# A change to a kernel

A Trainium2 kernel in raw Bass. Each change is traced through the code before it is run; then its result is given, and at the end why.

## The inputs

From the reference program:

~~~python
kernel_name = 'mk_decoder_preln_d4_seqx_r8_669df8'
~~~

The reference program's inputs, by name, type and shape:

~~~text
x: float32 [8, 128, 256]
ctx_1024: float32 [8, 128, 128]
fside_BxSx2_0: float32 [8, 128, 2]
mask_BxS2_bf1: bool [8, 128]
L0_attn_Wq: float32 [256, 256]
L0_attn_bq: float32 [256]
L0_attn_Wk: float32 [256, 256]
L0_attn_bk: float32 [256]
L0_attn_Wv: float32 [256, 256]
L0_attn_bv: float32 [256]
L0_attn_Wp: float32 [256, 256]
L0_attn_bp: float32 [256]
L0_xattn_Wq: float32 [256, 256]
L0_xattn_Wkv: float32 [128, 512]
L0_xattn_Wout: float32 [256, 256]
L0_xattn_bout: float32 [256]
L0_ffn_gate_w: float32 [1024, 256]
L0_ffn_gate_b: float32 [1024]
L0_ffn_val_w: float32 [1024, 256]
L0_ffn_val_b: float32 [1024]
L0_ffn_out_w: float32 [256, 1024]
L0_ffn_out_b: float32 [256]
L1_attn_W_q: float32 [256, 256]
L1_attn_W_kv: float32 [256, 256]
L1_attn_W_o: float32 [256, 256]
L1_xattn_Wq: float32 [256, 2048]
L1_xattn_Wk: float32 [128, 2048]
L1_xattn_Wv: float32 [128, 2048]
L1_xattn_Wo: float32 [2048, 256]
L1_xattn_gq: float32 [128]
L1_xattn_gk: float32 [128]
L1_ffn_w_gate: float32 [256, 8]
L1_ffn_w1: float32 [8, 256, 512]
L1_ffn_w3: float32 [8, 256, 512]
L1_ffn_w2: float32 [8, 512, 256]
L2_attn_w_qkv: float32 [256, 768]
L2_attn_w_out: float32 [256, 256]
L2_attn_decay_param: float32 [16]
L2_xattn_Wq: float32 [256, 256]
L2_xattn_bq: float32 [256]
L2_xattn_Wk: float32 [128, 256]
L2_xattn_bk: float32 [256]
L2_xattn_Wv: float32 [128, 256]
L2_xattn_bv: float32 [256]
L2_xattn_Wkv_dca: float32 [128, 512]
L2_xattn_bkv_dca: float32 [512]
L2_xattn_qn_w: float32 [16]
L2_xattn_qn_b: float32 [16]
L2_xattn_kn_w: float32 [16]
L2_xattn_kn_b: float32 [16]
L2_xattn_kn_dca_w: float32 [16]
L2_xattn_kn_dca_b: float32 [16]
L2_xattn_Wo: float32 [256, 256]
L2_xattn_bo: float32 [256]
L2_ffn_W_base: float32 [256, 256]
L2_ffn_b_base: float32 [256]
L2_ffn_A_s: float32 [256, 16]
L2_ffn_B_s: float32 [16, 256]
L2_ffn_A_r: float32 [6, 256, 16]
L2_ffn_B_r: float32 [6, 16, 256]
L2_ffn_W_router: float32 [256, 6]
L2_ffn_b_router: float32 [6]
L3_attn_W_in: float32 [256, 8512]
L3_attn_conv_w: float32 [4352, 4]
L3_attn_conv_b: float32 [4352]
L3_attn_A: float32 [64]
L3_attn_D: float32 [64]
L3_attn_dt_bias: float32 [64]
L3_attn_norm_w: float32 [4096]
L3_attn_W_out: float32 [4096, 256]
L3_xattn_Wq: float32 [256, 2048]
L3_xattn_Wk: float32 [128, 1024]
L3_xattn_Wv: float32 [128, 1024]
L3_xattn_Wo: float32 [2048, 256]
L3_ffn_down_w: float32 [256, 128]
L3_ffn_down_b: float32 [128]
L3_ffn_up_w: float32 [128, 256]
L3_ffn_up_b: float32 [256]
L3_ffn_router_w: float32 [256, 8]
L3_ffn_router_b: float32 [8]
L3_ffn_shared_w1: float32 [128, 128]
L3_ffn_shared_b1: float32 [128]
L3_ffn_shared_w2: float32 [128, 128]
L3_ffn_shared_b2: float32 [128]
L3_ffn_core_w: float32 [256, 256]
L3_ffn_core_b: float32 [256]
L3_ffn_e0_w1: float32 [128, 128]
L3_ffn_e0_b1: float32 [128]
L3_ffn_e0_w2: float32 [128, 128]
L3_ffn_e0_b2: float32 [128]
L3_ffn_e1_w1: float32 [128, 256]
L3_ffn_e1_b1: float32 [256]
L3_ffn_e1_w2: float32 [256, 128]
L3_ffn_e1_b2: float32 [128]
L3_ffn_e2_w1: float32 [128, 384]
L3_ffn_e2_b1: float32 [384]
L3_ffn_e2_w2: float32 [384, 128]
L3_ffn_e2_b2: float32 [128]
L3_ffn_e3_w1: float32 [128, 512]
L3_ffn_e3_b1: float32 [512]
L3_ffn_e3_w2: float32 [512, 128]
L3_ffn_e3_b2: float32 [128]
L3_ffn_e4_w1: float32 [128, 128]
L3_ffn_e4_b1: float32 [128]
L3_ffn_e4_w2: float32 [128, 128]
L3_ffn_e4_b2: float32 [128]
L3_ffn_e5_w1: float32 [128, 256]
L3_ffn_e5_b1: float32 [256]
L3_ffn_e5_w2: float32 [256, 128]
L3_ffn_e5_b2: float32 [128]
L3_ffn_e6_w1: float32 [128, 384]
L3_ffn_e6_b1: float32 [384]
L3_ffn_e6_w2: float32 [384, 128]
L3_ffn_e6_b2: float32 [128]
L3_ffn_e7_w1: float32 [128, 512]
L3_ffn_e7_b1: float32 [512]
L3_ffn_e7_w2: float32 [512, 128]
L3_ffn_e7_b2: float32 [128]
~~~

## The kernel

This version passes the check below. Parts that the changes do not touch are left out, as marked.

~~~python
from contextlib import ExitStack
import numpy as np
import concourse.bass as bass
from concourse import mybir
P = 128
NB = 8
C = 256
KC = C // P
TOK = NB * P
HALF = TOK // 2
F32 = mybir.dt.float32
BF16 = mybir.dt.bfloat16
# ... lines 13 to 22 left out
        self.eng, self.sem, self.n = eng, sem, 0
# ... lines 24 to 32 left out
        self.k, self.nc, self.name, self.sems, self.before = k, k.nc, name, [], k.used
# ... lines 34 to 39 left out
    def sb(self, name, shape, dt=F32):
        return self.ctx.enter_context(self.nc.sbuf_tensor(f"{self.name}_{name}", shape, dt))
    def sem(self, name):
        s = self.nc.alloc_semaphore(f"{self.name}_{name}")
        self.sems.append(s)
        return s
# ... lines 46 to 59 left out
        arena, at = k.arena[n % 2], k.width[image] if image else 0
# ... lines 61 to 70 left out
        at, self.end = self.end, self.end + n
# ... lines 72 to 81 left out
    out, at = {}, 0
# ... lines 83 to 86 left out
class Norm:
    BY_ACT, BY_DVE = (0, 1, 2, 6), (3, 4, 5, 7)
    def __init__(self, k, st, halves=None, turned=True, busy=True, measured=True):
# ... lines 90 to 169 left out
    def idle(self, pe, n, width=HALF, bank=7):
# ... lines 171 to 200 left out
    st = k.stage
    if min(batches) == 0:
        st.s_measured, k.left = st.sem("rows_measured"), 0
# ... lines 204 to 212 left out
def over(ap, n):
    return ap.unsqueeze(1).to_broadcast([ap.shape[0], n, *ap.shape[1:]])
# ... lines 215 to 219 left out
        self.k, self.E = k, E
# ... lines 221 to 225 left out
        self.first, self.second = t("first", E), t("second", E)
        self.at, self.top1, self.top2 = t("at"), t("top1"), t("top2")
        self.s_logits, self.s_z, self.s_e = st.sem("logits_ready"), st.sem("z_ready"), st.sem("z_exp_ready")
# ... lines 229 to 239 left out
        nc, E = self.k.nc, self.E
# ... lines 241 to 248 left out
        nc, E, c = self.k.nc, self.E, self.k.c
# ... lines 250 to 266 left out
class SmallHeads:
    def __init__(self, k, st, hd, parts, scale, causal=False, turned=False):
        self.k, self.nc, self.hd, self.parts, self.scale = k, k.nc, hd, parts, scale
        self.causal, self.turned = causal, turned
        self.E, self.M = 32 // hd, len(parts)
# ... lines 272 to 340 left out
        at = m * C + (c * P if self.per == 1 else 0)
# ... lines 342 to 346 left out
    def values(self, pe, s):
        b = s // self.per
        for half in range(2):
            pe.wait_ge(self.s_exp, (8 - self.M) * s + (4, 8 - self.M)[half])
            c = half if self.per == 1 else s % 2
            for m in range(self.M):
                for bank, at, w in self.outputs(s, c, m):
                    for slot in (2 * half, 2 * half + 1):
                        e = slot % self.E
                        first = e == 0 and (w or self.per == 1)
# ... lines 357 to 401 left out
    def copy_max(self, act, s):
        act.wait_ge(self.s_mTp, s + 1)
        self.nc.scalar.activation(self.mT[:, :], self.bank(s + 1, 3)[:, 0:P], ACT.Copy).then_inc(self.s_mT, 1)
# ... lines 405 to 413 left out
    def copy_out(self, act, s):
# ... lines 415 to 417 left out
        if self.M == 1:
            self.nc.scalar.activation(od.rearrange("p a n -> p (a n)"), self.bank(s, 0)[:, 0:2 * self.n],
                                      ACT.Copy).then_inc(self.s_oread, 1)
# ... lines 421 to 427 left out
    def act(self, act):
# ... lines 429 to 441 left out
        if self.turned:
            for n in (0, 2):
                act.wait_ge(self.s_onp, n + 1)
                self.nc.scalar.activation(self.onq[:, n, :, :].rearrange("p j c -> p (j c)"), self.k.ps[n][:, :],
                                          ACT.Copy).then_inc(self.s_ona, 1)
    def tables(self, dve, sel):
        self.nc.vector.tensor_copy(self.sel[:, :, :], sel).then_inc(self.s_set, 1)
        self.nc.vector.memset(self.mx[:, :], 0.0).then_inc(self.s_set, 1)
        if self.causal:
            self.nc.vector.tensor_copy(self.identr[:, :], self.k.ident).then_inc(self.s_set, 1)
            for n, mask in enumerate(("causal", "causalT")):
                self.nc.vector.tensor_copy(self.later[:, n, :, :], over(self.k.c[mask], 4)).then_inc(self.s_set, 1)
# ... lines 454 to 479 left out
    def dve(self, dve, between=lambda: None):
# ... lines 481 to 494 left out
        for n in range(4):
            dve.wait_ge(self.s_y, n + 1)
            own = x[:, 2 * n:2 * n + 2, :].rearrange("p b n -> p (b n)")
# ... lines 498 to 518 left out
        at, made = self.uses.index(use), j
# ... lines 520 to 541 left out
THREE = ((0, 0), (0, 1), (1, 0))
# ... lines 543 to 550 left out
def halve(k, pool, src, high, low, s_high, n, s_low):
    zero = k.c["zero"].to_broadcast([P, src.shape[-1]])
    k.nc.gpsimd.tensor_tensor(high, src, zero, ALU.add).then_inc(s_high, 1)
    pool.wait_ge(s_high, n)
    k.nc.gpsimd.tensor_tensor(low, src, high.bitcast(F32), ALU.subtract).then_inc(s_low, 1)
class WideHeads:
    def __init__(self, k, st, turns, kT=None):
# ... lines 558 to 563 left out
        self.sum = st.sb("sum", [P, 2, 4])
        self.pT = st.sb("pT", [P, 2, HALF])
        self.oh, self.ol = (st.sb(f"oT_{n}", [P, 2, HALF], F32R) for n in ("high", "low"))
# ... lines 567 to 624 left out
    def copy_out(self, act, u, tag):
        nc, tr = self.nc, self.turns
        for h in range(2):
            act.wait_ge(self.s_oTp, u * 2 + h + 1)
            since(act, self.s_y, 2 * u - 1 + h)
            nc.scalar.activation(self.oh[:, h, :], tr.bank(("o" + tag, h))[:, :], ACT.Copy).then_inc(self.s_oh, 1)
    def low_out(self, dve, u, tag):
        for h in range(2):
            dve.wait_ge(self.s_oh, u * 2 + h + 1)
            self.nc.vector.tensor_tensor(self.ol[:, h, :], self.turns.bank(("o" + tag, h))[:, :],
                                         self.oh[:, h, :].bitcast(F32), ALU.subtract).then_inc(self.s_oT, 1)
    def scored(self, tr, tag, h):
        return tr.bank(("s" + tag, h))
    def dve_probs(self, dve, step, u, h):
# ... lines 639 to 642 left out
        nc.vector.tensor_tensor(p3, p3, along(self.sum[:, h, :], P), ALU.mult).then_inc(self.s_p, 1)
# ... lines 644 to 662 left out
def l0_attn(k):
    nc, x, xnT, ps = k.nc, k.x, k.xnT, k.ps
    H, hd = 16, 16
    with Stage(k, "L0a", k.now) as st:
# ... lines 667 to 678 left out
        with nc.Block() as block:
# ... lines 680 to 727 left out
            def _(dve):
# ... lines 729 to 740 left out
                def values_in():
                    dve.wait_ge(a.s_zero, 1)
                    for n in range(4):
                        dve.wait_ge(s_v, n + 1)
                        for j in range(2):
                            pv = ps[4 + n][:, j * C:(j + 1) * C].rearrange("p (c r f) -> p c r f", c=KC, f=32)
                            for e in range(2):
                                own = slice(e * hd, (e + 1) * hd)
# ... lines 749 to 760 left out
    nc, x, xnT, ctxT, ps = k.nc, k.x, k.xnT, k.ctxT, k.ps
# ... lines 762 to 905 left out
def l0_ffn(k):
    nc, x, xn, ps = k.nc, k.x, k.xn, k.ps
    NH = 8
    H = NH * P
    with Stage(k, "L0f", k.now) as st:
# ... lines 911 to 933 left out
        gh = st.sb("gamma_h", [P, NB])
# ... lines 935 to 948 left out
        with nc.Block() as block:
# ... lines 950 to 953 left out
            def _(pool):
                nc.gpsimd.memset(magic[:, 0:1], ROUND).then_inc(s_magic, 1)
                nc.gpsimd.memset(magic[:, 1:2], -ROUND).then_inc(s_magic, 1)
                nc.gpsimd.tensor_copy(identb[:, :], k.ident).then_inc(s_idb, 1)
# ... lines 958 to 1009 left out
            def _(act):
# ... lines 1011 to 1031 left out
                nc.scalar.activation(xiT[:, 0, :], bank16[4], ACT.Copy).then_inc(s_xia, 1)
# ... lines 1033 to 1035 left out
                for n in range(NB + 1):
                    silu(n + 1)
                    if n:
                        act.wait_ge(s_hT, n)
                        since(act, s_y, n - 2)
                        nc.scalar.activation(hiT[:, (n - 1) % 2, :], bank16[4 + (n - 1) % 2],
                                             ACT.Copy).then_inc(s_hTc, 1)
# ... lines 1043 to 1053 left out
            def _(dve):
# ... lines 1055 to 1104 left out
                for n in range(NB):
# ... lines 1106 to 1114 left out
                    own = slice(n, n + 1)
# ... lines 1116 to 1118 left out
                    nc.vector.tensor_scalar(hsc[:, own], rgh[:, own], 127.0, None, ALU.mult).then_inc(s_scale, 1)
# ... lines 1120 to 1125 left out
def l1_attn(k):
    nc, x, xnT, ps = k.nc, k.x, k.xnT, k.ps
# ... lines 1128 to 1130 left out
    with Stage(k, "L1a", k.now) as st:
# ... lines 1132 to 1153 left out
        with nc.Block() as block:
# ... lines 1155 to 1224 left out
            def _(act):
                ln.scalar(act)
                for n in range(4):
                    act.wait_ge(s_wf, n + 1)
                    nc.scalar.activation(wf[:, n % 2, n // 2, :], ps[n][:, 0:F], ACT.Copy).then_inc(s_wfc, 1)
                for n, (f0, f1) in enumerate(CH):
                    act.wait_ge(s_wf, 4 + n + 1)
                    nc.scalar.activation(gw[0:f1 - f0, n, :], ps[4 + n][0:f1 - f0, 0:C], ACT.Copy).then_inc(s_wfc, 1)
# ... lines 1233 to 1240 left out
                for b in range(NB):
# ... lines 1242 to 1246 left out
                    nc.scalar.activation(prT[0:F - 2 * P, b % 2, 2, :], ps[6 + b % 2][0:F - 2 * P, 2 * P:3 * P],
                                         ACT.Copy).then_inc(s_prTc, 1)
# ... lines 1249 to 1295 left out
def l1_xattn(k):
    nc, ctxT, ps = k.nc, k.ctxT, k.ps
# ... lines 1298 to 1302 left out
    with Stage(k, "L1x", k.now) as st:
# ... lines 1304 to 1316 left out
        xh, xl = (st.sb(f"xnT_{n}", [P, KC, TOK], F32R) for n in ("high", "low"))
        wh, wl = (st.sb(f"w_{n}", [P, 2, KC * P], F32R) for n in ("high", "low"))
        mh, ml = (st.sb(f"product_{n}", [P, C], F32R) for n in ("high", "low"))
# ... lines 1320 to 1332 left out
        with nc.Block() as block:
# ... lines 1334 to 1440 left out
            def _(act):
                ln.scalar(act)
                for h in range(2):
                    act.wait_ge(s_ctx, h + 1)
                    nc.scalar.activation(rows_ctx[:, 4 * h:4 * h + 4, :],
                                         ps[4 + h][:, :].rearrange("p (b t) -> p b t", b=4), ACT.Copy).then_inc(s_rows, 1)
                act.wait_ge(s_gain, 1)
                nc.scalar.preload_act_table_set("natural_log_exp_and_others")
                def head(act, j, s, i):
# ... lines 1450 to 1452 left out
                    if now:
                        for h in range(2):
# ... lines 1455 to 1458 left out
                            nc.scalar.activation(a.qT[:, s, t], tr.bank(("q", h))[:, :], ACT.Copy).then_inc(s_qread, 1)
                    if back2:
                        act.wait_ge(s_mp, j - 1)
                        nc.scalar.activation(mh[:, :], tr.bank(("m", 0))[:, 0:C], ACT.Copy).then_inc(s_mh, 1)
# ... lines 1463 to 1468 left out
                    if now:
                        for h in range(2):
                            act.wait_ge(s_k, j * 2 + h + 1)
                            nc.scalar.activation(kk[:, s, 4 * h:4 * h + 4, :],
                                                 tr.bank(("k", h))[:, :].rearrange("p (b t) -> p b t", b=4),
                                                 ACT.Copy).then_inc(s_kread, 1)
# ... lines 1475 to 1487 left out
            def _(dve):
# ... lines 1489 to 1493 left out
                def head(dve, j, s, i):
# ... lines 1495 to 1497 left out
                    if back2:
# ... lines 1499 to 1501 left out
                        nc.vector.tensor_tensor(ml[:, :], tr.bank(("m", 0))[:, 0:C], mh[:, :].bitcast(F32),
                                                ALU.subtract).then_inc(s_ml, 1)
# ... lines 1504 to 1539 left out
def l1_ffn(k):
    nc, x, xn, xnT, ps = k.nc, k.x, k.xn, k.xnT, k.ps
    E, NI, NT = 8, 4, TILES
    I = NI * P
# ... lines 1544 to 1546 left out
    with Stage(k, "L1f", k.now) as st:
# ... lines 1548 to 1552 left out
        h, y = st.sb("hidden", [P, 2, I]), st.sb("y", [P, 3, C])
# ... lines 1554 to 1556 left out
        at, chosen = st.sb("row_in_expert", [P, NB, E]), st.sb("row_if_chosen", [P, 2, NB, E])
# ... lines 1558 to 1575 left out
        with nc.Block() as block:
# ... lines 1577 to 1622 left out
            def _(pe):
# ... lines 1624 to 1646 left out
                def hidden(t, first):
                    pe.wait_ge(s_xTc, t + 1)
                    if t < E:
                        pe.wait_ge(s_we[t], 16)
                    if t >= 2:
                        pe.wait_ge(s_h, t - 1)
                    for m, sem in enumerate((s_g, s_u)):
                        for kc in range(KC):
                            mm = nc.tensor.matmul(ps[2 * (t % 2) + m][:, :], rowsT[:, t % 2, kc, :],
                                                  experts[:, bass.ds(first + (m * KC + kc) * I, I)], start=(kc == 0),
                                                  stop=(kc == KC - 1))
                        mm.then_inc(sem, 1)
# ... lines 1659 to 1674 left out
                first = {}
# ... lines 1676 to 1687 left out
            def _(act):
                ln.scalar(act)
                ln.read(act)
                nc.scalar.activation(full[:, 0, :, 0:C], xn[:, :, :], ACT.Copy).then_inc(s_full, 1)
# ... lines 1692 to 1694 left out
                nc.scalar.activation(full[:, 1, :, 0:C], xn[:, :, :], ACT.Copy).then_inc(s_full, 1)
                nc.scalar.preload_act_table(ACT.Silu)
                for t in range(NT + 1):
# ... lines 1698 to 1702 left out
                    if t:
# ... lines 1704 to 1706 left out
                        nc.scalar.activation(hT[:, (t - 1) % 2, :, :].rearrange("p n t -> p (n t)"), ps[4][:, :],
                                             ACT.Copy).then_inc(s_hTc, 1)
                nc.scalar.preload_act_table(ACT.Sqrt)
            @block.vector
            def _(dve):
# ... lines 1712 to 1716 left out
                nc.vector.tensor_tensor(r.eq[:, :, :], r.first[:, :, :], r.second[:, :, :], ALU.add).then_inc(s_both, 1)
# ... lines 1718 to 1740 left out
                for t in range(-1, NT + 1):
# ... lines 1742 to 1748 left out
                    if t + 1 < NT:
# ... lines 1750 to 1756 left out
                        own, src = (t + 1) % 5, rows_in[:, (t + 1) % 3, :]
                        nc.vector.tensor_copy(gate[:, own:own + 1], src[:, C + 1:C + 2])
                        nc.vector.tensor_copy(token[:, own:own + 1], src[:, C:C + 1]).then_inc(s_meta, 1)
                    if t >= 1:
# ... lines 1761 to 1764 left out
                        own = (t - 1) % 5
# ... lines 1766 to 1770 left out
    nc, x, xnT, ps = k.nc, k.x, k.xnT, k.ps
# ... lines 1772 to 1912 left out
def l2_xattn(k):
    nc, x, xnT, ctxT, ps = k.nc, k.x, k.xnT, k.ctxT, k.ps
    H, hd, MAIN = 16, 16, P - 16
    with Stage(k, "L2x", k.now) as st:
# ... lines 1917 to 1932 left out
        with nc.Block() as block:
# ... lines 1934 to 1973 left out
            def _(act):
# ... lines 1975 to 1990 left out
                for half in range(2):
                    for m in range(2):
                        for c in range(KC):
                            act.wait_ge(s_t, 4 * half + 2 * m + c + 1)
                            bank = ps[4 + 2 * m + c][:, :].rearrange("p (b t) -> p b t", b=4)
                            own = slice(half * HALF, (half + 1) * HALF)
# ... lines 1997 to 2008 left out
            def _(dve):
# ... lines 2010 to 2012 left out
                for b in range(NB):
# ... lines 2014 to 2019 left out
                    nc.vector.tensor_tensor(h3, h3, along(mean[:, b, :], hd), ALU.subtract).then_inc(s_cent, 1)
# ... lines 2021 to 2048 left out
def l2_ffn(k):
    nc, x, xnT, ps = k.nc, k.x, k.xnT, k.ps
    E, R = 6, 16
    A = R + E * R
    with Stage(k, "L2f", k.now) as st:
# ... lines 2054 to 2065 left out
        with nc.Block() as block:
# ... lines 2067 to 2100 left out
            def _(act):
                ln.scalar(act)
                r.exponent(act)
                for half in range(2):
                    act.wait_ge(s_hT, half + 1)
                    nc.scalar.activation(hT[0:A, half * HALF:(half + 1) * HALF], ps[4 + half][0:A, :],
                                         ACT.Copy).then_inc(s_hTc, 1)
# ... lines 2108 to 2135 left out
def l3_attn(k):
    nc, x, xnT, ps = k.nc, k.x, k.xnT, k.ps
# ... lines 2138 to 2141 left out
    with Stage(k, "L3a", k.now) as st:
# ... lines 2143 to 2146 left out
        xh, xl = (st.sb(f"xnT_{n}", [P, KC, TOK], F32R) for n in ("high", "low"))
        wh, wl = (st.sb(f"w_{n}", [P, 2, 2 * KC * P], F32R) for n in ("high", "low"))
        wz, wx = ([[t[:, s, m * KC * P:(m + 1) * KC * P].rearrange("p (k n) -> p k n", k=KC) for t in (wh, wl)]
                   for s in range(2)] for m in range(2))
        at = 2 * KC * P + C
# ... lines 2152 to 2183 left out
        S = {n: st.sem(n) for n in (
            "dt_psum", "zdt", "abs_dt", "exp_dt", "exp1_dt", "log_dt", "bc_psum", "bc_first", "bc_conv",
            "bc_ready", "cb_psum", "cb_ready", "da_ready", "z_psum", "x_psum", "z_read", "x_scaled", "x_read",
            "x_conv", "x_ready", "xt_psum", "xt_read", "diff_psum", "diff_read", "dec_ready",
            "y_psum", "y_read", "y_ready", "pair_small", "wo_ready", "out_done", "sq_ready", "sq_added",
            "ms_psum", "zero_set", "dve_step", "d_ready", "x_high", "x_low", "w_high",
# ... lines 2190 to 2214 left out
        with nc.Block() as block:
# ... lines 2216 to 2226 left out
            def _(pe):
# ... lines 2228 to 2308 left out
                def pair(pe, j, s, i):
                    first = is_first(j)
# ... lines 2311 to 2321 left out
                    for at_d, (name, wm, sem) in enumerate((("x", wx[s], "x_psum"), ("z", wz[s], "z_psum"))):
# ... lines 2323 to 2364 left out
            def _(act):
                ln.scalar(act)
                ln.done(act)
                nc.scalar.activation(xh[:, :, :], xnT[:, :, :], ACT.Copy).then_inc(S["x_high"], 1)
# ... lines 2369 to 2385 left out
                def sums(n):
                    t = slice(n * HALF, (n + 1) * HALF)
                    act.wait_ge(S["cs_psum"], n + 1)
                    nc.scalar.activation(csh[:, t], ps[n][:, :], ACT.Copy).then_inc(S["cs_copy"], 1)
# ... lines 2390 to 2412 left out
                def pair(act, j, s, i):
                    first = is_first(j)
# ... lines 2415 to 2454 left out
            def _(dve):
# ... lines 2456 to 2458 left out
                nc.vector.tensor_copy(identr[:, :], k.ident).then_inc(S["mask_set"], 1)
                nc.vector.tensor_copy(later[:, :, :], over(k.c["causalT"], 4)).then_inc(S["mask_set"], 1)
                dve.wait_ge(S["x_high"], 1)
                nc.vector.tensor_tensor(xl[:, :, :], xnT[:, :, :], xh[:, :, :].bitcast(F32),
                                        ALU.subtract).then_inc(S["x_low"], 1)
                dve.wait_ge(s_w, 16)
                dve.wait_ge(S["dt_psum"], 1)
                nc.vector.tensor_tensor(zdt[:, :, :], ps[0][:, :].rearrange("p (b h) -> p b h", b=NB),
                                        over(w["dt_bias"], NB), ALU.add).then_inc(S["zdt"], 1)
# ... lines 2468 to 2474 left out
                nc.vector.tensor_tensor(da[:, :, :], dt[:, :, :], over(w["A"], NB), ALU.mult).then_inc(S["da_ready"], 1)
# ... lines 2476 to 2530 left out
                def pair(dve, j, s, i):
                    first = is_first(j)
# ... lines 2533 to 2576 left out
            def _(pool):
# ... lines 2578 to 2584 left out
                def steps(pool, i):
# ... lines 2586 to 2590 left out
                    nc.gpsimd.tensor_tensor(lrow[:, :, :], over(csn[:, dp, :].rearrange("p a t -> p (a t)"), 2),
                                            along(rows[:, 5:7], P), ALU.mult)
                    nc.gpsimd.tensor_tensor(rrow[:, :, :], over(csr[:, dp, :].rearrange("p a t -> p (a t)"), 4),
# ... lines 2594 to 2603 left out
                def pair(pool, j, s, i):
# ... lines 2605 to 2609 left out
                    w2 = slot[s][:, 0:2 * KC * P]
                    nc.gpsimd.tensor_tensor(wh[:, s, :], w2, k.c["zero"].to_broadcast([P, 2 * KC * P]),
                                            ALU.add).then_inc(S["w_high"], 1)
                    pool.wait_ge(S["w_high"], j + 1)
                    nc.gpsimd.tensor_tensor(wl[:, s, :], w2, wh[:, s, :].bitcast(F32),
                                            ALU.subtract).then_inc(S["w_split"], 1)
                    if not early(j):
                        pool.wait_ge(S["xt_read"], j * 2 - 2)
                    hs = slice(j * 2, j * 2 + 2) if isinstance(j, int) else bass.ds(j * 2, 2)
# ... lines 2619 to 2638 left out
def l3_xattn(k):
    nc, ctxT, ps = k.nc, k.ctxT, k.ps
# ... lines 2641 to 2645 left out
    with Stage(k, "L3x", k.now) as st:
# ... lines 2647 to 2653 left out
        xh, xl = (st.sb(f"xnT_{n}", [P, KC, TOK], F32R) for n in ("high", "low"))
        ctxm = st.sb("ctx_kept", [P, NB, P])
        mh, ml = (st.sb(f"products_{n}", [P, 2, 2 * C], F32R) for n in ("high", "low"))
# ... lines 2657 to 2665 left out
        with nc.Block() as block:
# ... lines 2667 to 2677 left out
            def _(pool):
# ... lines 2679 to 2682 left out
                for h in range(2):
                    t = slice(h * HALF, (h + 1) * HALF)
                    nc.gpsimd.tensor_scalar(neg[:, t], neg[:, t], 1.0, BIG, ALU.subtract, ALU.mult).then_inc(s_mask, 1)
            @block.tensor
            def _(pe):
# ... lines 2688 to 2696 left out
                for h in range(2):
                    for b in range(4):
                        mm = nc.tensor.transpose(ps[4 + h][:, b * P:(b + 1) * P],
                                                 ctxT[:, (4 * h + b) * P:(4 * h + b + 1) * P], k.ident)
# ... lines 2701 to 2703 left out
                def head(pe, j, s, i):
                    at = j if isinstance(j, int) else None
                    now, back, back2 = (at is None or 0 <= at - n < H for n in range(3))
                    if now:
                        pe.wait_ge(s_ml, j + 1)
                        for h in range(2):
                            tr.free(pe, j, ("q", h))
                            for kc in range(KC):
                                for n, (m, r) in enumerate(THREE):
# ... lines 2713 to 2737 left out
                ln.idle(pe, 2)
            @block.scalar
            def _(act):
                def first_high():
                    act.wait_ge(s_mp, 1)
                    nc.scalar.activation(mh[:, 0, :], ps[6][:, :], ACT.Copy).then_inc(s_mh, 1)
                ln.scalar(act, first_high)
                nc.scalar.preload_act_table(ACT.Exp)
                def head(act, j, s, i):
                    at = j if isinstance(j, int) else None
                    now, back, back2 = (at is None or 0 <= at - n < H for n in range(3))
                    if now:
                        for h in range(2):
                            act.wait_ge(s_q, j * 2 + h + 1)
                            since(act, a.s_s, j * 2 - 2)
                            nc.scalar.activation(a.qT[:, s, h * HALF:(h + 1) * HALF], tr.bank(("q", h))[:, :],
                                                 ACT.Copy).then_inc(s_qread, 1)
                    if now or back:
                        act.wait_ge(s_mp, j + 2)
                        nc.scalar.activation(mh[:, 1 - s, :], ps[7][:, :], ACT.Copy).then_inc(s_mh, 1)
# ... lines 2758 to 2764 left out
            def _(dve):
                def first_low():
                    dve.wait_ge(s_mh, 1)
                    nc.vector.tensor_tensor(ml[:, 0, :], ps[6][:, :], mh[:, 0, :].bitcast(F32),
                                            ALU.subtract).then_inc(s_ml, 1)
# ... lines 2770 to 2778 left out
                def head(dve, j, s, i):
# ... lines 2780 to 2785 left out
                    if now or back:
                        dve.wait_ge(s_mh, j + 2)
                        nc.vector.tensor_tensor(ml[:, 1 - s, :], ps[7][:, :], mh[:, 1 - s, :].bitcast(F32),
                                                ALU.subtract).then_inc(s_ml, 1)
# ... lines 2790 to 2807 left out
def l3_ffn(k):
    nc, x, xnT, ps = k.nc, k.x, k.xnT, k.ps
    HID = [1, 2, 3, 4, 1, 2, 3, 4]
# ... lines 2811 to 2816 stand in the diff
        down, rout, core = (w[n].rearrange("p (k n) -> p k n", k=KC) for n in ("down", "router", "core"))
        w1 = w["w1"].rearrange("p (c n) -> p c n", c=NCH + 1)
# ... lines 2819 to 2824 stand in the diff
        u0 = st.sb("u0", [P, NCH])
        u0e = st.sb("u0_by_expert", [P, NCH, E])
        d = st.sb("idle_out", [E, P])
        gates = st.sb("gates", [P, NB, E + 1])
        idle = st.sb("idle_weights", [P, NB, E])
        idleT = st.sb("idle_weightsT", [E, TOK])
        b2sum = st.sb("b2_sum", [P, P])
        gdiff, gexp, g1, g2 = (st.sb(n, [P, NB]) for n in ("gdiff", "gexp", "g1", "g2"))
        acc = st.sb("acc", [P, NB, P])
        accT = st.sb("accT", [P, TOK])
        r = Router(k, st, E, ps[7])
# ... lines 2836 to 2847 stand in the diff
                for c in range(sizes[e]):
                    for half in range(2):
                        yield e, c, half, n
                        n += 1
        ln = Norm(k, st)
        with nc.Block() as block:
# ... lines 2854 to 2860 left out
            def _(pool):
                nc.gpsimd.memset(u0e[:, :, :], 0.0).then_inc(s_bias, 1)
                pool.wait_ge(s_w, 16)
                ln.read(pool)
                add_bias(nc, x, w["up_b"], s_bias)
                pool.wait_ge(s_bias, 2)
                add_bias(nc, x, w["core_b"], s_bias)
                pool.wait_ge(s_u0, 1)
# ... lines 2869 to 2874 stand in the diff
                pe.wait_ge(s_w, 16)
                for half in range(2):
                    for kc in range(KC):
                        mm = nc.tensor.matmul(ps[half][:, :], down[:, kc, :], xnT[:, kc, half * HALF:(half + 1) * HALF],
                                              start=(kc == 0), stop=(kc == KC - 1))
                    mm.then_inc(s_h, 1)
                r.matmuls(rout)
# ... lines 2882 to 2915 stand in the diff
                        bank = ps[4 + 2 * (e % 2) + half]
                        for j in range(4):
                            b = 4 * half + j
                            for c in range(sizes[e]):
                                mm = nc.tensor.matmul(bank[:, j * P:(j + 1) * P], u[:, e % 2, c, b * P:(b + 1) * P],
# ... lines 2921 to 2930 stand in the diff
                        pe.wait_ge(s_yr, 2 * E + b // 4 + 1)
                        pe.wait_ge(s_u, done[E + 1])
                    mm = nc.tensor.transpose(ps[b // 4][:, (b % 4) * P:(b % 4 + 1) * P], acc[:, b, :], k.ident)
                    if b % 4 == 3:
# ... lines 2935 to 2946 left out
            def _(act):
                ln.scalar(act)
                act.wait_ge(s_w, 16)
                nc.scalar.activation(u0[:, :], b1[:, 0:NCH], ACT.Gelu).then_inc(s_u0, 1)
# ... lines 2951 to 2953 left out
                                         bias=w["down_b"]).then_inc(s_hc, 1)
                for half in range(2):
                    act.wait_ge(s_hc, half + 1)
                    nc.scalar.activation(gh[:, half * HALF:(half + 1) * HALF], hb[:, half, :],
# ... lines 2958 to 2970 stand in the diff
                    act.wait_ge(s_at, half + 1)
                    nc.scalar.activation(accT[:, half * HALF:(half + 1) * HALF], ps[half][:, :],
                                         ACT.Copy).then_inc(s_atc, 1)
            @block.vector
            def _(dve):
# ... lines 2976 to 2979 left out
                step(nc.vector.tensor_tensor(r.z[:, :, :], r.logits, over(w["b_router"], NB), ALU.add))
                step(nc.vector.tensor_tensor(r.z[:, :, :], r.z[:, :, :], over(k.c["cost"], NB), ALU.subtract))
                r.softmax(dve, step)
                r.top_two(step)
                nc.vector.tensor_tensor(gdiff[:, :], r.top2[:, :], r.top1[:, :], ALU.subtract).then_inc(s_gd, 1)
# ... lines 2985 to 2988 left out
                step(nc.vector.memset(gates[:, :, E:E + 1], 0.1))
                step(nc.vector.tensor_tensor(r.first[:, :, :], r.first[:, :, :], along(g1[:, :], E), ALU.mult))
                step(nc.vector.tensor_tensor(r.second[:, :, :], r.second[:, :, :], along(g2[:, :], E), ALU.mult))
                step(nc.vector.tensor_tensor(gates[:, :, 0:E], r.first[:, :, :], r.second[:, :, :], ALU.add))
# ... lines 2993 to 3021 stand in the diff
                    dve.wait_ge(s_o, n + 1)
                    nc.vector.tensor_tensor(x[:, 2 * n:2 * n + 2, :], x[:, 2 * n:2 * n + 2, :],
                                            ps[4 + n][:, :].rearrange("p (b n) -> p b n", b=2),
                                            ALU.add).then_inc(s_x, 1)
# ... lines 3026 to 3029 left out
def program(nc, dram, parts, width, out):
    k = K()
    k.nc, k.dram, k.parts, k.width, k.out = nc, dram, parts, width, out
    with ExitStack() as ctx:
        k.ps = [ctx.enter_context(nc.psum_tensor(f"bank{i}", [P, HALF], F32)) for i in range(8)]
# ... lines 3035 to 3040 left out
        k.ident = k.c["ident"]
# ... lines 3042 to 3063 left out
        for n, stage in enumerate(STAGES):
# ... lines 3065 to 3082 left out
def constants():
    i = np.arange(P)
    c = {"ident": np.eye(P), "ln_eps": np.full((P, 1), 1e-5), "ones": np.ones((P, P)), "zero": np.zeros((P, 1)), "triu": (i[:, None] <= i[None, :]) * 1.0,
# ... lines 3086 to 3102 left out
def head_ones(hd, key_parts=np.ones((P, 1), np.float32)):
    own = (np.arange(32)[None, :] // hd == np.arange(32 // hd)[:, None]).astype(np.float32)
    return (key_parts[:, :, None, None] * own[None, None]).reshape(P, -1)
def selectors(key_parts=np.ones((P, 1), np.float32)):
    M = key_parts.shape[1]
    row = np.arange(P)[:, None, None] % 32 - M * np.arange(4)[None, :, None]
    return sum(-1.0 * (row == m) * key_parts[None, None, :, m] for m in range(M)).astype(np.float32).reshape(P, -1)
def of_halves(i, what):
    q, main, dca = (np.tile(np.asarray(i[f"L2_xattn_{n}_{what}"]), 8)[:, None] for n in ("qn", "kn", "kn_dca"))
    own, zero = own_rows(16) > 0, np.zeros((), np.float32)
    return np.concatenate([q] + [np.where(own[:, e:e + 1], n, zero) for e in range(2) for n in (main, dca)], 1)
def images(i):
# ... lines 3115 to 3171 left out
    p3 = {n: [np.asarray(i[f"L3_ffn_{e}_{n}"]) for e in experts] for n in ("w1", "b1", "w2", "b2")}
    w1 = np.concatenate(p3["w1"], 1)
    im["const"]["cost"] = each(np.float32(1e-7) * np.array([2 * 128 * h for h in (128, 256, 384, 512) * 2], np.float32))
    im["L3f"] = {"down": rows(i["L3_ffn_down_w"]), "router": rows(i["L3_ffn_router_w"]),
                 "core": rows(i["L3_ffn_core_w"]), "up": np.asarray(i["L3_ffn_up_w"]), "w1": w1,
                 "w2": rows(np.concatenate(p3["w2"])), "b1": cols(np.concatenate(p3["b1"])),
# ... lines 3178 to 3181 left out
def kernel(**inputs):
# ... lines 3183 to 3194 left out
    arrays["L1f"] = np.stack([np.concatenate([rows(inputs[f"L1_ffn_{n}"][e]) for n in ("w1", "w3", "w2")], 1)
# ... lines 3196 to 3223 left out
def wave_inverse():
    n, f = np.arange(16), np.arange(9)
    turn = 2 * np.pi * n[:, None] * f[None, :] / 16
    part = np.stack([np.cos(turn), -np.sin(turn)], 1) / 16
    inv = np.zeros((16, 16, 2, 16, 9))
    for h in range(16):
        inv[h, :, :, h, :] = part
    return inv.reshape(C, 288)
~~~

## The check

Each version is built for the chip and then run in the instruction-level simulator with its race detector on. The run must end, and the outputs must be finite and agree with the reference within bounds. A version can fail by a data race, a semaphore race, a deadlock, NaN or inf, wrong values, a read of memory that it has not written, or a refusal by the build. The simulator fills memory that was never written with NaN and refuses most reads of bytes that still belong to an earlier tile.

## Change 1, to the kernel above

~~~diff
--- before.py
+++ after.py
@@ -2811,6 +2811,7 @@
     E, NCH = len(HID), sum(HID)
     first = [sum(HID[:e]) for e in range(E)] + [NCH]
     sizes = HID + [1]
+    ROUNDED = sum(HID[:2])
     with Stage(k, "L3f", k.now) as st:
         img = k.now.img
         w = sbuf_views(img, *k.parts["L3f"])
@@ -2819,6 +2820,8 @@
         w2 = w["w2"].rearrange("p (c n) -> p c n", c=NCH + 1)
         b1 = w["b1"]
         gh = st.sb("gelu_hT", [P, TOK])
+        ghh, ghl = (st.sb(f"gelu_hT_{n}", [P, TOK], F32R) for n in ("high", "low"))
+        w1h, w1l = (st.sb(f"w1_{n}", [P, (NCH + 1 - ROUNDED) * P], F32R) for n in ("high", "low"))
         hb = st.sb("hT", [P, 2, HALF])
         gx = st.sb("gelu_xT", [P, KC, TOK])
         u = st.sb("u", [P, 2, 4, TOK])
@@ -2836,12 +2839,15 @@
         s_w = k.now.s_img
         s_h, s_hc, s_gh, s_gx = (st.sem(n) for n in ("h_psum", "h_read", "gelu_h", "gelu_x"))
         s_u0, s_u0e, s_dp, s_d = (st.sem(n) for n in ("u0", "u0_placed", "idle_psum", "idle_ready"))
-        s_it, s_itc, s_c, s_acc0 = (st.sem(n) for n in ("idleT_psum", "idleT_ready", "corr_psum", "acc_started"))
+        s_it, s_itc, s_c = (st.sem(n) for n in ("idleT_psum", "idleT_ready", "corr_psum"))
+        s_corr = st.sem("corr_added")
         s_gd, s_ge, s_idle, s_up, s_u = (st.sem(n) for n in ("gate_diff", "gate_exp", "idle_w", "u_psum", "u_ready"))
         s_y, s_yr, s_at, s_atc, s_o = (st.sem(n) for n in ("y_psum", "y_read", "accT_psum", "accT_ready", "out_psum"))
         s_bias, s_dve, s_x, s_out = st.sem("bias_added"), st.sem("dve_step"), st.sem("x_added"), st.sem("output_stored")
         k.s_out = s_out
+        s_ghh, s_ghl, s_w1h, s_w1l = (st.sem(n) for n in ("gelu_h_high", "gelu_h_low", "w1_high", "w1_low"))
         done = [2 * sum(sizes[:e]) for e in range(E + 2)]
+        part = (NCH + 1 - ROUNDED) * P // 3
         def hidden_units():
             n = 0
             for e in range(E + 1):
@@ -2869,6 +2875,9 @@
                 for e in range(E):
                     ins = nc.gpsimd.tensor_copy(u0e[:, first[e]:first[e] + HID[e], e], u0[:, first[e]:first[e] + HID[e]])
                 ins.then_inc(s_u0e, 1)
+                for n in range(3):
+                    t, of = slice(n * part, (n + 1) * part), slice(ROUNDED * P + n * part, ROUNDED * P + (n + 1) * part)
+                    halve(k, pool, w["w1"][:, of], w1h[:, t], w1l[:, t], s_w1h, n + 1, s_w1l)
             @block.tensor
             def _(pe):
                 ln.tensor(pe)
@@ -2882,34 +2891,42 @@
                 def hidden(e, c, half, n):
                     if n >= 4:
                         pe.wait_ge(s_u, n - 3)
-                    nc.tensor.matmul(ps[n % 4][:, :], w1[:, first[e] + c, :], gh[:, half * HALF:(half + 1) * HALF],
-                                     start=True, stop=True).then_inc(s_up, 1)
+                    tok = slice(half * HALF, (half + 1) * HALF)
+                    if first[e] < ROUNDED:
+                        nc.tensor.matmul(ps[n % 4][:, :], w1[:, first[e] + c, :], gh[:, tok], start=True,
+                                         stop=True).then_inc(s_up, 1)
+                        return
+                    own = slice((first[e] + c - ROUNDED) * P, (first[e] + c - ROUNDED + 1) * P)
+                    pe.wait_ge(s_w1l, (own.stop - 1) // part + 1)
+                    pe.wait_ge(s_ghl, 2)
+                    for at, (m, r) in enumerate(THREE):
+                        mm = nc.tensor.matmul(ps[n % 4][:, :], (w1h, w1l)[m][:, own], (ghh, ghl)[r][:, tok],
+                                              start=(at == 0), stop=(at == 2))
+                    mm.then_inc(s_up, 1)
                 pe.wait_ge(s_gh, 2)
-                for unit in hidden_units():
-                    if unit[3] < 4:
-                        hidden(*unit)
-                pe.wait_ge(s_u0e, 1)
-                for c in range(NCH):
-                    mm = nc.tensor.matmul(ps[6][0:E, 0:P], u0e[:, c, :], w2[:, c, :], start=(c == 0),
-                                          stop=(c == NCH - 1))
-                mm.then_inc(s_dp, 1)
-                pe.wait_ge(s_idle, 1)
-                for b in range(NB):
-                    if b % 4 == 0:
-                        pe.wait_ge(s_gh, 2)
-                    mm = nc.tensor.transpose(ps[4 + b // 4][0:E, (b % 4) * P:(b % 4 + 1) * P], idle[:, b, :], k.ident)
-                    if b % 4 == 3:
-                        mm.then_inc(s_it, 1)
-                pe.wait_ge(s_itc, 2)
-                pe.wait_ge(s_d, 1)
-                for b in range(NB):
-                    mm = nc.tensor.matmul(ps[4 + b // 4][:, (b % 4) * P:(b % 4 + 1) * P], idleT[:, b * P:(b + 1) * P],
-                                          d[:, :], start=True, stop=True)
-                    if b % 4 == 3:
-                        mm.then_inc(s_c, 1)
-                pe.wait_ge(s_acc0, 2)
+                def idle_outputs():
+                    pe.wait_ge(s_u0e, 1)
+                    for c in range(NCH):
+                        mm = nc.tensor.matmul(ps[0][0:E, 0:P], u0e[:, c, :], w2[:, c, :], start=(c == 0),
+                                              stop=(c == NCH - 1))
+                    mm.then_inc(s_dp, 1)
+                def turn_idle():
+                    pe.wait_ge(s_idle, 1)
+                    for b in range(NB):
+                        mm = nc.tensor.transpose(ps[b // 4][0:E, (b % 4) * P:(b % 4 + 1) * P], idle[:, b, :], k.ident)
+                        if b % 4 == 3:
+                            mm.then_inc(s_it, 1)
+                def correct():
+                    pe.wait_ge(s_itc, 2)
+                    for b in range(NB):
+                        mm = nc.tensor.matmul(ps[2 + b // 4][:, (b % 4) * P:(b % 4 + 1) * P],
+                                              idleT[:, b * P:(b + 1) * P], d[:, :], start=True, stop=True)
+                        if b % 4 == 3:
+                            mm.then_inc(s_c, 1)
                 def out(e):
                     pe.wait_ge(s_u, done[e + 1])
+                    if e == 1:
+                        pe.wait_ge(r.s_z, 1)
                     for half in range(2):
                         if e >= 2:
                             pe.wait_ge(s_yr, 2 * (e - 2) + half + 1)
@@ -2921,10 +2938,17 @@
                                                       w2[:, first[e] + c, :], start=(c == 0), stop=(c == sizes[e] - 1))
                         mm.then_inc(s_y, 1)
                 for e, c, half, n in hidden_units():
-                    if n >= 4:
-                        hidden(e, c, half, n)
+                    if n == 4:
+                        pe.wait_ge(s_d, 1)
+                    if n in (8, 9):
+                        pe.wait_ge(s_itc, n - 7)
+                    if n in (14, 15):
+                        pe.wait_ge(s_corr, n - 13)
+                    hidden(e, c, half, n)
                     if e and c == 0 and half == 1:
                         out(e - 1)
+                        if e <= 3:
+                            (idle_outputs, turn_idle, correct)[e - 1]()
                 out(E)
                 for b in range(NB):
                     if b % 4 == 0:
@@ -2958,13 +2982,28 @@
                                          ACT.Gelu).then_inc(s_gh, 1)
                 ln.done(act)
                 nc.scalar.activation(gx[:, :, :], xnT[:, :, :], ACT.Gelu).then_inc(s_gx, 1)
+                for half in range(2):
+                    act.wait_ge(s_gh, half + 1)
+                    nc.scalar.activation(ghh[:, half * HALF:(half + 1) * HALF], gh[:, half * HALF:(half + 1) * HALF],
+                                         ACT.Copy).then_inc(s_ghh, 1)
                 r.exponent(act)
                 act.wait_ge(s_gd, 1)
                 nc.scalar.activation(gexp[:, :], gdiff[:, :], ACT.Exp).then_inc(s_ge, 1)
                 for e, c, half, n in hidden_units():
-                    act.wait_ge(s_up, n + 1)
+                    if n not in (4, 8):
+                        act.wait_ge(s_up, n + 1)
                     if e >= 2:
                         act.wait_ge(s_y, 2 * (e - 2) + 2)
+                    if n == 4:
+                        act.wait_ge(s_dp, 1)
+                        nc.scalar.activation(d[:, :], ps[0][0:E, 0:P], ACT.Copy).then_inc(s_d, 1)
+                        act.wait_ge(s_up, n + 1)
+                    if n == 8:
+                        for m in range(2):
+                            act.wait_ge(s_it, m + 1)
+                            nc.scalar.activation(idleT[:, m * HALF:(m + 1) * HALF], ps[m][0:E, :],
+                                                 ACT.Copy).then_inc(s_itc, 1)
+                        act.wait_ge(s_up, n + 1)
                     nc.scalar.activation(u[:, e % 2, c, half * HALF:(half + 1) * HALF], ps[n % 4][:, :], ACT.Gelu,
                                          bias=b1[:, first[e] + c:first[e] + c + 1]).then_inc(s_u, 1)
                 for half in range(2):
@@ -2993,29 +3032,31 @@
                 nc.vector.tensor_scalar(idle[:, :, :], gates[:, :, 0:E], -1.0, 1.0, ALU.mult,
                                         ALU.add).then_inc(s_idle, 1)
                 b2 = w["b2"].rearrange("p (e l) -> p e l", e=E + 1)
+                for half in range(2):
+                    t = slice(half * HALF, (half + 1) * HALF)
+                    dve.wait_ge(s_ghh, half + 1)
+                    nc.vector.tensor_tensor(ghl[:, t], gh[:, t], ghh[:, t].bitcast(F32), ALU.subtract).then_inc(s_ghl, 1)
                 step(nc.vector.tensor_reduce(b2sum[:, :], b2[:, 0:E, :].rearrange("p e l -> p l e"), AX.X, ALU.add))
                 step(nc.vector.scalar_tensor_tensor(b2sum[:, :], b2[:, E, :], 0.1, b2sum[:, :], ALU.mult, ALU.add))
-                dve.wait_ge(s_dp, 1)
-                nc.vector.tensor_copy(d[:, :], ps[6][0:E, 0:P]).then_inc(s_d, 1)
-                for half in range(2):
-                    dve.wait_ge(s_it, half + 1)
-                    nc.vector.tensor_copy(idleT[:, half * HALF:(half + 1) * HALF], ps[4 + half][0:E, :]).then_inc(s_itc, 1)
-                for half in range(2):
-                    dve.wait_ge(s_c, half + 1)
-                    nc.vector.tensor_tensor(acc[:, 4 * half:4 * half + 4, :],
-                                            ps[4 + half][:, :].rearrange("p (b l) -> p b l", b=4),
-                                            over(b2sum[:, :], 4), ALU.add).then_inc(s_acc0, 1)
-                dve.wait_ge(s_acc0, 2)
                 for e in range(E + 1):
+                    if e == 2:
+                        for half in range(2):
+                            dve.wait_ge(s_c, half + 1)
+                            dve.wait_ge(s_yr, 2 * (e - 1) + half + 1)
+                            own = acc[:, 4 * half:4 * half + 4, :]
+                            nc.vector.tensor_tensor(own, own, ps[2 + half][:, :].rearrange("p (b l) -> p b l", b=4),
+                                                    ALU.add).then_inc(s_corr, 1)
                     for half in range(2):
                         dve.wait_ge(s_y, 2 * e + half + 1)
-                        if e:
+                        if e == 2:
+                            dve.wait_ge(s_corr, half + 1)
+                        elif e:
                             dve.wait_ge(s_yr, 2 * (e - 1) + half + 1)
                         for j in range(4):
                             b = 4 * half + j
                             ins = nc.vector.scalar_tensor_tensor(
                                 acc[:, b, :], ps[4 + 2 * (e % 2) + half][:, j * P:(j + 1) * P], gates[:, b, e:e + 1],
-                                acc[:, b, :], ALU.mult, ALU.add)
+                                acc[:, b, :] if e else b2sum[:, :], ALU.mult, ALU.add)
                         ins.then_inc(s_yr, 1)
                 dve.wait_ge(s_bias, 3)
                 for n in range(4):
~~~

### Trace

1. Hunks in order.
 - Hunk 1 adds `ROUNDED = sum(HID[:2])` = 3.
 - Hunk 2 adds F32R tiles: `ghh`, `ghl` [128, 1024] and `w1h`, `w1l` [128, 18*128].
 - Hunk 3 drops `s_acc0`, adds `s_corr`, `s_ghh`, `s_ghl`, `s_w1h`, `s_w1l`, and sets `part` = 18*128/3 = 768.
 - Hunk 4 gives Pool three `halve` calls.
 - Hunk 5 splits `hidden` into a plain and a three-pass path. It turns the idle-expert work into `idle_outputs` (bank 0), `turn_idle` (banks 0, 1) and `correct` (banks 2, 3), and adds `pe.wait_ge(r.s_z, 1)` to `out(1)`.
 - Hunk 6 interleaves those in the unit loop with waits at n = 4, 8, 9, 14, 15.
 - Hunk 7: ScalarE makes `ghh`, `d` and `idleT`.
 - Hunk 8: VectorE makes `ghl`, starts `acc` from `b2sum`, and adds the correction at e = 2.

2. Tables. `HID` gives `first` = 0,1,3,6,10,11,13,16,20 and `done` = 0,2,6,12,20,22,26,32,40,42. Units: e0 n=0–1, e1 n=2–5, e2 n=6–11, e3 n=12–19, the last expert n=40–41. Growth is 2*4096 + 2*9216 = 26624 bytes per partition. The image and arena widths are left out, so a total cannot be formed. The visible large tiles of this stage come to about 64 KB before the change, which does not by itself suggest a refusal.

3. Weight split. Does Pool read weights that have arrived, and does PE wait for the right third? Pool passes `pool.wait_ge(s_w, 16)` earlier. Slices of `w["w1"]` run from 384 to 384+2304 = 2688 = 21*128, exactly the width. `halve` waits `s_high` to n+1 = 1, 2, 3 before reading `high` for the subtraction. PE waits `(own.stop - 1) // part + 1`: unit e2 c0 has stop 128, giving 1; the last has stop 2304, giving 3. As 768 = 6*128, no `own` crosses a third. Both operands are SBUF, so Pool touches no PSUM. Closed.

4. Activation split. ScalarE waits `s_gh` half+1, then writes `ghh` and increments `s_ghh`. VectorE waits `s_ghh` half+1 and writes `ghl`. PE's `pe.wait_ge(s_ghl, 2)` covers both `ghl` halves and, through VectorE's wait, both `ghh` halves. Could VectorE block ScalarE? The `ghh` copies stand before `r.exponent(act)` and need only `s_gh`, so there is no cycle. The Trainium skill's activation page says copy is filler in every table set, so a Copy beside Gelu is legal.

5. The three-pass matmul: `THREE` gives high·high, high·low, low·high, with start at 0 and stop at 2 in one bank, both operands F32R, 128 stationary columns and 512 moving. The dropped low·low term is the same one the other split stages drop. e0 and e1 (`first` 0, 1 < 3) stay plain; e2 (`first` 3) indexes from 0. No index goes negative.

6. First trips on PE. n=0..3 fill banks 0–3. After n=3, `out(0)` waits `s_u` 2 and writes banks 4, 5. `idle_outputs` then writes bank 0, and unit 0's reader finished by `s_u` ≥ 1. Does n=4 overwrite bank 0 before `d` is copied? PE has `if n == 4: pe.wait_ge(s_d, 1)`. ScalarE at n=4 skips the first `s_up` wait, waits `s_dp` 1, copies `d`, then waits `s_up` 5. PE needs `s_d`; ScalarE needs `s_dp`, issued earlier on PE. No cycle. Units 2 and 3 on ScalarE need only `s_up` 3, 4, already issued.

7. Banks 4 and 5 formerly came behind `s_acc0`. Can `out(0)` now meet an older user? Idle transposes and corrections have left those banks. Norm's lines are left out, but `s_u` 2 follows ScalarE's `act.wait_ge(s_gd, 1)`, which puts VectorE past routing, and the `gx` read of the whole normalized `xnT`. On the printed dependencies any Norm evacuation feeding `xnT` precedes it.

8. Bank 7 holds router logits. `out(1)` writes banks 6, 7 after `s_u` 6 and `r.s_z` 1. VectorE reads `r.logits` into `r.z` before the later routing steps, and `s_u` already implies `s_gd`, after `r.top_two`. So even apart from `s_z`, the logits have been read. Closed by `act.wait_ge(s_gd, 1)`.

9. `turn_idle` follows `out(1)`, whose `s_u` 6 means banks 0 and 1 (n=4, 5) were read. It waits `s_idle` and raises `s_it` to 1 and 2. ScalarE at n=8 first waits `s_y` 2 (from `out(0)`), then copies banks 0, 1 to `idleT`, raising `s_itc`, then waits `s_up` 9. PE at n=8 and 9 waits `s_itc` 1 and 2 before rewriting banks 0 and 1. The second transpose batch and the first copy touch different banks. Closed.

10. `correct` comes after n=13 and `out(2)`. `out(2)` waits `s_u` 12, so banks 2 and 3 (n=10, 11) are read. `idleT` is covered by `s_itc` 2, `d` by the earlier `s_d` wait. Each column block uses start and stop; nothing accumulates across blocks, so clearing the bank's bits is harmless. VectorE at e=2 waits `s_c` 1 and `s_yr` 3, adds bank 2 to `acc` half 0; then `s_c` 2, `s_yr` 4 and bank 3. PE's n=14 and 15 wait `s_corr` 1 and 2. Can VectorE wait for ever? `out(2)` needs `s_yr` 1, 2, produced at e=0; `s_yr` 3, 4 need only `out(1)`. No cycle.

11. `acc` chain. At e=0 the in1 operand is `b2sum[:, :]`, so `acc` needs no prior value, and `b2sum` is finished through `step`, whose body is left out but already separated two dependent `b2sum` operations. e=1 waits `s_yr` 1, 2. e=2 waits `s_corr` half+1, which follows `s_yr` 3 or 4. e=3 waits `s_yr` 5, 6 from e=2. The sum is b2sum + all gated outputs + correction, the same terms reordered. Each operation has one PSUM tensor input, as the skill's PSUM page requires.

12. Middle and last trips. n=20 (e4) on ScalarE waits `s_y` 6, from `out(2)` after n=13. `out(3)` after n=21 waits `s_u` 20. n=41 leads to `out(7)`, then `out(8)` waits `s_u` 42; the final transposes into banks 0 and 1 wait `s_yr` 17, 18, reached as 2*9 increments. The old split of n<4 and n≥4 is gone and every n is issued once. `s_acc0` has no remaining printed user.

13. Forecast. No ordering hole, cycle or unwritten read appears. The riskiest access is unit 14 rewriting bank 2 over the correction, closed by `pe.wait_ge(s_corr, n - 13)`. What remains is the unseen SBUF total with 26 KiB more. A pass is expected.

Verdict before the run: it passes the check (chance of passing: 87 in 100).

### Result

The version passed the check.

## Why change 1 passed

A near version failed with a data race:

~~~text
RaceCondition: Single-core race (core 0)
READ(L3f_gelu_hT) without proper synchronization with prior op WRITE(L3f_gelu_hT) which is Activation instruction #1558, but this READ is only synchronized with Activation instructions through #1557.
Prior Instruction I-15565 : ACT Activation wait:S[L3f_h_read]>=1 out=[dt.float32@L3f_gelu_hT_set:[[1024, 128], [1, 512]]] in=[dt.float32@L3f_hT_set:[[1024, 128], [1, 512]], 0, 1, 0] func=ActivationFunctionType.Gelu  update:S[L3f_gelu_h]++1
[cut]
~~~

From that version to this one:

~~~diff
--- before.py
+++ after.py
@@ -2984,4 +2984,5 @@
                 nc.scalar.activation(gx[:, :, :], xnT[:, :, :], ACT.Gelu).then_inc(s_gx, 1)
                 for half in range(2):
+                    act.wait_ge(s_gh, half + 1)
                     nc.scalar.activation(ghh[:, half * HALF:(half + 1) * HALF], gh[:, half * HALF:(half + 1) * HALF],
                                          ACT.Copy).then_inc(s_ghh, 1)
~~~

The easiest place to break is ScalarE reading back what ScalarE has just written. It writes `gh` with the Gelu activations that end in `.then_inc(s_gh, 1)`. After the `gx` activation, the new loop copies each half of `gh` into `ghh`. ScalarE's queue order does not count as synchronization between its own activations for the checker; `act.wait_ge(s_gh, half + 1)` does. Half 0 waits for 1 and half 1 for 2, matching the two Gelu increments.

The near version differs by that one line. Its message names a READ of `L3f_gelu_hT`, synchronized with Activation instructions only through #1557, against the write by #1558. That write is printed as I-15565, a Gelu that waits `L3f_h_read` for 1 and increments `L3f_gelu_h`, so it is the first half. The reader is cut, but the one added line stands directly before the `ghh` copy and the race goes with it, so the reader is the `ghh` copy of half 0.

The rule comes from the message and the repair: a read needs synchronization that covers the writing instruction, even on the same engine. Engines have deep pipelines, so a wait between two instructions of one engine is often required.

Downstream, `dve.wait_ge(s_ghh, half + 1)` orders VectorE's read of `gh` and `ghh`, and `pe.wait_ge(s_ghl, 2)` orders the matmuls. Whether the near version would read stale bytes on a chip, with two activations between the write and the read, is not run.

The trace in hindsight. Step 4 decided it: it quoted the `s_gh` half+1 wait before the `ghh` copy, which is the line the near version lacks, though it did not dwell on the same-engine hazard.

Step 10 has one false phrase: "`s_yr` 3, 4 need only `out(1)`". VectorE at e=1 also waits `s_yr` 2*(1-1)+half+1, that is 1 and 2, so `out(0)` is needed too; there is still no cycle.

Step 2 left the space total open; the build and the run settle that it fits. Step 7 leaned on Norm's left-out lines and step 11 on the left-out body of `step`; the pass shows no reported race there.

To carry over. When a change adds a ScalarE copy that reads a tile an earlier ScalarE activation wrote, check that a wait on the writer's semaphore, with the count for that half, stands before the copy.
